# A change to a kernel

A Trainium2 kernel in raw Bass. Each change is traced through the code before it is run; then its result is given, and at the end why.

## The inputs

From the reference program:

~~~python
kernel_name = 'mk_recurrent_d2_jaxref_r8_e56ce1'
~~~

The reference program's inputs, by name, type and shape:

~~~text
L0_attn_x: float32 [4, 512, 128]
L0_attn_Wq: float32 [128, 128]
L0_attn_Wk: float32 [128, 128]
L0_attn_Wv: float32 [128, 128]
L0_attn_Wo: float32 [128, 128]
L0_attn_bo: float32 [128]
L0_attn_lambda_q1: float32 [8]
L0_attn_lambda_k1: float32 [8]
L0_attn_lambda_q2: float32 [8]
L0_attn_lambda_k2: float32 [8]
L0_attn_delta_gain: float32 [8]
L0_attn_cos_head_delta: float32 [8]
L0_attn_cos_logit_scale_raw: float32 []
L0_attn_subln_weight: float32 [16]
L0_ffn_Wqkv: float32 [384, 128]
L0_ffn_bqkv: float32 [384]
L0_ffn_Wo: float32 [128, 128]
L0_ffn_bo: float32 [128]
L0_ffn_g1: float32 [128]
L0_ffn_be1: float32 [128]
L0_ffn_g2: float32 [128]
L0_ffn_be2: float32 [128]
L0_ffn_Wg: float32 [8, 128]
L0_ffn_W1: float32 [8, 128, 512]
L0_ffn_b1: float32 [8, 512]
L0_ffn_W2: float32 [8, 512, 128]
L0_ffn_b2: float32 [8, 128]
L1_attn_in_proj_w: float32 [4, 512, 128]
L1_attn_conv_w: float32 [4, 256, 4]
L1_attn_conv_b: float32 [4, 256]
L1_attn_x_proj_w: float32 [4, 40, 256]
L1_attn_dt_proj_w: float32 [4, 256, 8]
L1_attn_dt_proj_b: float32 [4, 256]
L1_attn_A_log: float32 [4, 256, 16]
L1_attn_D: float32 [4, 256]
L1_attn_out_proj_w: float32 [4, 128, 256]
L1_ffn_router_w: float32 [8, 128]
L1_ffn_rg: float32 [8, 128, 512]
L1_ffn_ru: float32 [8, 128, 512]
L1_ffn_rd: float32 [8, 512, 128]
L1_ffn_sg: float32 [128, 1024]
L1_ffn_su: float32 [128, 1024]
L1_ffn_sd: float32 [1024, 128]
~~~

## The kernel

This version passes the check below. Parts that the changes do not touch are left out, as marked.

~~~python
import concourse.bass as bass
from concourse import mybir
from contextlib import ExitStack
fp32 = mybir.dt.float32
bf16 = mybir.dt.bfloat16
u32 = mybir.dt.uint32
ALU = mybir.AluOpType
ACT = mybir.ActivationFunctionType
AX = mybir.AxisListType
P = 128
B, N, D = 4, 512, 128
T = B * N
# ... lines 13 to 32 left out
def build_stages(nc, A, out):
    keep = ExitStack()
    with keep:
        def sb(stack, name, shape, dtype=fp32):
            return stack.enter_context(nc.sbuf_tensor(name, shape, dtype))
# ... lines 38 to 53 left out
        with keep0:
# ... lines 55 to 402 left out
            with st2:
# ... lines 404 to 438 left out
                sem = lambda name: st2.enter_context(nc.semaphore(name))
# ... lines 440 to 444 left out
                s_cst, s_ones, s_cum, s_rk, s_rows, s_zf, s_scat, s_dch = map(sem, ("consts2", "ones_ready2", "counts_ready", "ranks2", "rows_known2", "rows_cleared2", "scattered2", "vector_steps2"))
# ... lines 446 to 454 left out
                with nc.Block() as block:
# ... lines 456 to 469 left out
                    def _(sp):
# ... lines 471 to 485 left out
                        def turn(q, more):
# ... lines 487 to 506 left out
                    def _(pool):
# ... lines 508 to 535 left out
                        def turn(q, more):
                            for k in range(PER):
                                if k == 2 and more:
                                    pool.wait_ge(s_pvd, unit(q, 4))
                                    copy_v(q * 2 + 2, 0)
                                pool.wait_ge(s_dn, blk(q, k + 1))
                                gather_weights(q, q * PER + (k + AHEAD), k % 2, k + AHEAD)
                            if more:
                                pool.wait_ge(s_pvd, unit(q, 8))
                                copy_v(q * 2 + 3, 1)
# ... lines 546 to 551 left out
                    def _(pe):
# ... lines 553 to 608 left out
                        def turn(q, u):
                            pe.wait_ge(s_pvs, unit(q, u + 1))
                            for t in range(4):
                                last = nc.tensor.transpose(bank_pv[:, P * t:P * t + P], pvs[:, P * t:P * t + P], ident[:, :])
                            last.then_inc(s_pvt, 1)
# ... lines 614 to 746 left out
            with st3:
# ... lines 748 to 763 left out
                sem = lambda name: st3.enter_context(nc.semaphore(name))
# ... lines 765 to 886 left out
        with st4:
# ... lines 888 to 924 left out
            sem = lambda name: st4.enter_context(nc.semaphore(name))
# ... lines 926 to 935 left out
            with nc.Block() as block:
                @block.sync
                def _(sp):
# ... lines 939 to 961 left out
                    def turn(q, more):
                        for i in range(2):
                            if more:
                                sp.wait_ge(s_tc, at(q, 2, i + 1))
                                sp.wait_ge(s_clr, 1)
                                load_rows(q * 2 + (2 + i), i)
                            sp.wait_ge(s_ec, at(q, 2, i + 1))
                            sp.wait_ge(s_clr, 1)
                            for k in range(3):
                                n = min(P, CAP - P * k)
                                sp.dma_start(eo_dram[bass.ds((q * 2 + i) * CAP + P * k, n), :], eo[0:n, i, k, :]).then_inc(s_es[i], 16)
                            if more:
                                load_weights(q * 2 + (2 + i), i)
# ... lines 975 to 1000 left out
                def _(pe):
                    for s in (s_gu, s_od, s_tp, s_gu8, s_ed):
                        pe.sem_inc(s, LEAD)
                    mm = nc.tensor.matmul
# ... lines 1005 to 1061 left out
                def _(act):
# ... lines 1063 to 1080 left out
                    def experts(q, more):
                        for i in range(2):
# ... lines 1083 to 1094 left out
                            nc.scalar.activation(eo[0:CAP - 2 * P, i, 2, :], e_bank[0:CAP - 2 * P, 2, :], ACT.Copy).then_inc(s_ec, 1)
# ... lines 1096 to 1169 left out
        with st5:
            UN = 32
            DR, HR, MR, KR = 8, 8, 8, 4
            DIRECT = 3
            y_bank = [st5.enter_context(nc.psum_tensor(f"y_bank{i}", [P, 512], fp32)) for i in range(2)]
            dbx = [st5.enter_context(nc.psum_tensor(f"dbx{i}", [P, 512], fp32)) for i in range(3)]
            slots = st5.enter_context(nc.psum_tensor("slots", [P, 3, 512], fp32))
            slot = [slots[:, i, :] for i in range(3)]
            dt_dram = nc.dram_tensor("dt_turn", [2, 256, 512], fp32).ap()
# ... lines 1179 to 1189 left out
            dtr = sb(st5, "dtr", [P, 2, 8, 512])
            scaled = sb(st5, "scaled", [P, 2, 4, 8, 4, 32])
            Cc = sb(st5, "Cc", [P, 5, 512])
            Bb = sb(st5, "Bb", [P, 2, 512])
            BT = sb(st5, "BT", [P, 2, 4, 16])
            xc = sb(st5, "xc", [P, 2, 2, 512])
            du = sb(st5, "du", [P, 2, 2, 512])
            spread = sb(st5, "spread_sb", [P, 4, P])
            zs = sb(st5, "zs", [P, 2, 2, 512])
            dt = sb(st5, "dt", [P, 2, 512])
            duT = sb(st5, "duT", [P, 2, 4, 256])
            dbc = sb(st5, "dbc", [41, 512])
            dec = sb(st5, "decay", [P, DR, 512])
            hs = sb(st5, "hs", [P, HR, 512])
            hcm = sb(st5, "hcm", [P, MR, 512])
            hck = sb(st5, "hck", [P, KR, 512])
            back = dtr[:, 1, :, :].rearrange("p (b i) (t d) -> p b i t d", i=2, d=D)
            sem = lambda name: st5.enter_context(nc.semaphore(name))
            s_cst, s_wpre, s_wpost, s_wz, s_zero, s_neg = map(sem, ("consts5", "pre_weights", "post_weights", "z_weights", "w_dt_cleared", "a_steps"))
            s_xi, s_z, s_xp, s_btp, s_dtp, s_dup, s_op = map(sem, ("xi_in_psum", "z_in_psum", "xproj_in_psum", "bT_in_psum", "dt_in_psum", "duT_in_psum", "out_in_psum"))
            s_xc, s_zs, s_dbc, s_dut, s_bt, s_ab, s_ln, s_out = map(sem, ("xc_ready", "zs_ready", "dbc_ready", "duT_ready", "bT_ready", "abs_and_exp_ready", "softplus_log", "x_of_layer"))
            s_ac, s_dd = map(sem, ("a_and_d_of_layer", "d_diag_ready"))
            s_dt, s_dtc, s_dun, s_yv = map(sem, ("dt_in_psum_ready", "dt_copied", "du_ready", "yv_ready"))
            s_k = [sem(f"scaled_by_b{k}") for k in range(3)]
# ... lines 1214 to 1220 stand in the diff
            for p in range(UN):
                units.append((DIRECT, p // 4) if p % 4 == 3 else main[len(units) - p // 4])
            place = {x: p for p, x in enumerate(units)}
            order_in_main = {x: m for m, x in enumerate(main)}
            at = lambda l, n, per, k: l * (4 * per) + (per * n + k)
            by_parity = lambda l, n, per: l * (2 * per) + per * (n // 2 + 1)
            def wait(engine, semaphore, value):
                if not (isinstance(value, int) and value <= 0):
                    engine.wait_ge(semaphore, value)
            bank_of = [p % 3 for p in range(6)] + [0, 1] + [p % 3 for p in range(24)]
            freed_by = lambda p: max([q for q in range(p) if bank_of[q] == bank_of[p]] + [q - UN for q in range(UN) if bank_of[q] == bank_of[p]])
            first = lambda l, b: isinstance(l, int) and l == 0 and b == 0
# ... lines 1233 to 1241 left out
            with nc.Block() as block:
                @block.sync
                def _(sp):
                    def turn(semaphore, value):
                        if not (isinstance(value, int) and value <= 0):
                            sp.wait_ge(semaphore, value)
                            sp.sem_inc(s_turn, 1)
# ... lines 1249 to 1251 left out
                    def load_z_part(l):
                        sp.dma_start(w_in[:, 256:512], A["w_in"][bass.ds(l, 1), :, 256:512].rearrange("o p e -> p (o e)")).then_inc(s_wz, 16)
                    def load_pre(l):
                        one = lambda x: x[bass.ds(l, 1)]
                        sp.dma_start(w_xp[:, :, :], one(A["w_xp"]).rearrange("o p k e -> p (o k) e")).then_inc(s_wpre, 16)
                        sp.dma_start(w_dt[0:8, :], one(A["w_dt"]).rearrange("o p e -> p (o e)")).then_inc(s_wpre, 16)
                        sp.dma_start(w_dt[40:41, :].rearrange("o (h p) -> o h p", p=P), one(A["pre_cols"])[:, :, 2:4].rearrange("o p h -> o h p"), allow_slow_non_contiguous=True).then_inc(s_wpre, 16)
                        sp.dma_start(pre_cols[:, :], one(A["pre_cols"]).rearrange("o p e -> p (o e)")).then_inc(s_wpre, 16)
                    def load_post(l):
                        sp.dma_start(w_out[:, :, :], A["w_out"][bass.ds(l, 1)].rearrange("o p k e -> p (o k) e")).then_inc(s_wpost, 16)
                    def store_bc(l, n):
                        turn(s_dbc, at(l, n, 1, 1))
                        sp.dma_start(bc_dram[n % 2], dbc[8:40, :]).then_inc(s_bst, 16)
                        turn(s_bst, at(l, n, 16, 16))
# ... lines 1266 to 1268 left out
                    def spread_direct(l, n):
                        turn(s_hc, at(l, n - 1, UN, 0))
                        spread_rows(Bb[:, n % 2, :], n, 4 * DIRECT, s_c3[n % 2])
                        spread_rows(Cc[:, 3 + n % 2, :], n, 16 + 4 * DIRECT, s_c3[n % 2])
                    def spread_c(l, n, k):
                        turn(s_hc, at(l, n - 1, UN, weighed(k, 7)))
                        spread_rows(Cc[:, k, :], n, 16 + 4 * k, s_cb[k])
# ... lines 1276 to 1293 stand in the diff
                        if b == 0:
                            turn(s_wc, l * 4 + 4)
                            load_x_part(l + 1)
                        if b == 3:
                            turn(s_z, at(l, 3, 2, 2))
# ... lines 1299 to 1306 left out
                        if b == 0 and not first(l, b):
                            turn(s_op, at(l, 0, 1, 0))
                            load_post(l)
                        spread_c(l, b + 1, 1)
                    sp.wait_ge(s_zero, 1)
                    load_pre(0)
                    sp.dma_start(a_all[:, :, :], A["a_log"]).then_inc(s_cst, 16)
                    sp.dma_start(d_all[:, :, :], A["d_col"].rearrange("l p h -> p l h")).then_inc(s_cst, 16)
                    sp.dma_start(fold[:, :], A["fold"]).then_inc(s_cst, 16)
                    sp.dma_start(spread[:, :, :], A["spread"]).then_inc(s_cst, 16)
# ... lines 1317 to 1337 stand in the diff
                def _(pool):
                    nc.gpsimd.memset(w_dt[:, :], 0.0).then_inc(s_zero, 1)
                    def gather(t):
# ... lines 1341 to 1343 left out
                    def scale_by_b(l, n, x):
                        j, kk = x % 4, x // 4
                        if x == 0:
                            wait(pool, s_bx, at(l, n - 1, UN, last_of(2) + 1))
                            pool.wait_ge(s_bt, at(l, n, 1, 1))
                            pool.wait_ge(s_dut, at(l, n, 1, 1))
                            pool.sem_inc(s_turn, 1)
                        nc.gpsimd.tensor_scalar(scaled[:, (n + 1) % 2, kk, :, j, :], duT[:, n % 2, kk, :].rearrange("p (g c) -> p g c", c=32),
                                                BT[:, n % 2, kk, 4 + j:5 + j], 1.0, ALU.mult, ALU.mult).then_inc(s_k[1], 1)
                    def weigh(l, b, p):
                        k, g = units[p]
                        pool.wait_ge(s_sc, at(l, b, UN, p + 1))
                        if k == DIRECT:
                            wait(pool, s_fk, at(l, b, 2, g // 4))
                            if g == 0:
                                pool.wait_ge(s_c3[b % 2], by_parity(l, b, 128))
                            nc.gpsimd.tensor_tensor(hck[:, g % KR, :], hs[:, p % HR, :], Cc[:, 3 + b % 2, :], ALU.mult).then_inc(s_hc, 1)
                        else:
                            m, q = order_in_main[k, g], place[k, g - 1]
                            if m % 4 == 1:
                                wait(pool, s_fm, at(l, b, 6, m // 4 - 1))
# ... lines 1365 to 1368 left out
                    def make_tap(l, tap):
# ... lines 1370 to 1372 left out
                        nc.gpsimd.tensor_tensor(w_tap[:, tap, :], w_in[:, 0:256], conv_row[:, tap, :], ALU.mult).then_inc(s_wc, 1)
                    def step(l, b):
                        for p in range(UN):
                            if units[p][0] == DIRECT or units[p][1] % 2 == 1:
                                weigh(l, b, p)
                            if p < 4:
                                for x in range(4 * p, 4 * p + 4) if first(l, b) else (8 + 2 * p, 9 + 2 * p):
                                    scale_by_b(l, b, x)
                            if first(l, b) and p in (4, 6, 8, 10):
                                gather(12 + (p - 4) // 2)
                            if p >= 28:
                                for x in (2 * (p - 28), 2 * (p - 28) + 1):
                                    scale_by_b(l, b + 1, x)
                            if b == 2 and p in (6, 8, 10, 12):
                                make_tap(l, (p - 6) // 2)
                    for b in range(3):
# ... lines 1389 to 1398 stand in the diff
                def _(pe):
                    mm = nc.tensor.matmul
                    def xi(l, n, h, taps, dst=slot):
                        if taps[0] == 0:
                            if h == 1:
                                pe.wait_ge(s_wc, layer(l, n) * 4 + 4)
                                if n >= 4:
                                    pe.wait_ge(s_out, at(l, n - 4, 1, 1))
                                else:
                                    wait(pe, s_out, at(l, n, 1, 1) - 4)
                                if dst is slot:
                                    wait(pe, s_dut, at(l, n, 1, 0))
                        for d in taps:
                            last = mm(dst[h][:, d:512], w_tap[:, 3 - d, P * h:P * h + P], XT[:, n % 4, 0:512 - d], start=(d == 0), stop=(d == 3))
                        if taps[-1] == 3:
                            last.then_inc(s_xi, 1)
                    def z(l, n, h):
                        wait(pe, s_wz, layer(l, n) * 16)
                        pe.wait_ge(s_dut, at(l, n, 1, 1))
                        if h == 1:
                            wait(pe, s_out, at(l, n, 1, -1))
                        elif not first(l, n):
                            pe.wait_ge(s_xc, at(l, n + 1, 2, 2))
                        e = 256 + P * h
                        mm(slot[2 * h][:, :], w_in[:, e:e + P], XT[:, n % 4, :], start=True, stop=True).then_inc(s_z, 1)
                    def x_proj(l, n, h):
                        if h == 0:
                            if not first(l, n):
                                pe.wait_ge(s_zs, at(l, n - 1, 1, 1))
                            pe.wait_ge(s_xc, at(l, n, 2, 2))
                            pe.wait_ge(s_wpre, layer(l, n) * 64 + 64)
                        last = mm(slot[2][0:40, :], w_xp[:, h, :], xc[:, n % 2, h, :], start=(h == 0), stop=(h == 1))
                        if h == 1:
                            last.then_inc(s_xp, 1)
                    def turn_b(l, n):
                        pe.wait_ge(s_dbc, at(l, n, 1, 1))
                        for kk in range(4):
                            last = mm(slot[2][:, 40 * kk:40 * kk + 40], dbc[0:40, P * kk:P * kk + P], ident[0:40, 0:40], start=True, stop=True)
                        last.then_inc(s_btp, 1)
                    def dt_proj(l, n, h):
                        pe.wait_ge(s_dbc, at(l, n, 1, 1))
                        pe.wait_ge(s_one, 1)
                        mm(slot[h][:, :], w_dt[:, P * h:P * h + P], dbc[:, :], start=True, stop=True).then_inc(s_dtp, 1)
                    def turn_du(l, n, h):
                        if h == 1:
                            pe.wait_ge(s_bt, at(l, n, 1, 1))
                            wait(pe, s_out, at(l, n - 1, 1, 0))
                        else:
                            pe.wait_ge(s_dtc, at(l, n, 1, 2))
                        pe.wait_ge(s_dun, at(l, n, 2, h + 1))
                        for kk in range(4):
                            last = nc.tensor.transpose(slot[2 * h][:, P * kk:P * kk + P], du[:, n % 2, h, P * kk:P * kk + P], ident[:, :])
                        last.then_inc(s_dup, 1)
                    def out_proj(l, b, h):
                        if h == 0:
                            if not (isinstance(l, int) and (l, b) == (3, 3)):
                                pe.wait_ge(s_bt, at(l, b, 1, 3))
                            wait(pe, s_out, at(l, b, 1, 0))
                            pe.wait_ge(s_yv, at(l, b, 2, 2))
                            pe.wait_ge(s_wpost, l * 16 + (0 if b < 0 else 16))
                        last = mm(slot[2][:, :], w_out[:, h, :], zs[:, b % 2, h, :], start=(h == 0), stop=(h == 1))
                        if h == 1:
                            last.then_inc(s_op, 1)
                    def input_of(l, b, p):
                        k, g = units[p]
                        if g == 0:
                            if k == DIRECT:
# ... lines 1466 to 1471 stand in the diff
                        else:
                            for kk in range(4):
                                last = nc.tensor.transpose(dbx[bank_of[p]][:, P * kk:P * kk + P], scaled[:, (b + k) % 2, kk, g, :, :].rearrange("p j c -> p (j c)"), ident[:, :])
                            last.then_inc(s_bx, 1)
                    def start_y(l, b, h):
                        if h == 0:
                            pe.wait_ge(s_dd, l * 2 + 2)
                        wait(pe, s_yv, at(l, b, 2, h - 1))
                        for q in range(4):
                            c = slice(32 * q, 32 * q + 32)
                            last = mm(y_bank[h][c, :], d_diag[:, h, c], xc[:, b % 2, h, :], start=True, stop=False, tile_position=(0, 32 * q), skip_group_check=True)
                        last.then_inc(s_ys, 1)
                    def fold_quad(l, b, k, h):
                        pe.wait_ge(s_hc, at(l, b, UN, weighed(k, 4 * h + 3)))
                        for q in range(4):
                            g = 4 * h + q
                            src = hck[:, g % KR, :] if k == DIRECT else hcm[:, order_in_main[k, g] % MR, :]
                            last = mm(y_bank[h][32 * q:32 * q + 32, :], fold[:, :], src, start=False, stop=((k, h) in ((DIRECT - 1, 0), (DIRECT, 1))), tile_position=(0, 32 * q), skip_group_check=True)
                        last.then_inc(s_fk if k == DIRECT else s_fm, 1)
                    def step(l, b):
# ... lines 1492 to 1536 stand in the diff
                    for h in range(2):
                        x_proj(0, 0, h)
                    turn_b(0, 0)
                    for h in range(2):
                        dt_proj(0, 0, h)
# ... lines 1542 to 1556 stand in the diff
                        out_proj(3, 3, h)
                @block.scalar
                def _(act):
                    def silu_xi(l, n, src=slot):
                        act.wait_ge(s_wpre, layer(l, n) * 64 + 64)
                        wait(act, s_ys, at(l, n - 1, 2, 0))
                        for h in (1, 0):
                            act.wait_ge(s_xi, at(l, n, 2, 2 - h))
                            nc.scalar.activation(xc[:, n % 2, h, :], src[h][:, :], ACT.Silu, bias=pre_cols[:, h:h + 1]).then_inc(s_xc, 1)
                    def silu_z(l, b):
                        wait(act, s_op, at(l, b, 1, -1))
                        act.wait_ge(s_z, at(l, b, 2, 2))
                        nc.scalar.activation(zs[:, b % 2, :, :], slots[:, 0:3:2, :], ACT.Silu).then_inc(s_zs, 1)
                    def copy_dbc(l, n):
                        wait(act, s_bst, at(l, n, 16, 0))
                        act.wait_ge(s_one, 1)
                        act.wait_ge(s_xp, at(l, n, 1, 1))
                        nc.scalar.activation(dbc[0:40, :], slot[2][0:40, :], ACT.Copy).then_inc(s_dbc, 1)
                    def copy_dut(l, n):
                        wait(act, s_k[1], at(l, n - 1, 16, 0))
                        act.wait_ge(s_dup, at(l, n, 2, 2))
                        nc.scalar.activation(duT[:, n % 2, :, :].rearrange("p k (h c) -> p h k c", c=P), slots[:, 0:3:2, :].rearrange("p h (k c) -> p h k c", c=P), ACT.Copy).then_inc(s_dut, 1)
                    def copy_bt(l, n):
                        wait(act, s_k[1], at(l, n - 1, 16, 0))
# ... lines 1581 to 1587 stand in the diff
                        act.wait_ge(s_dun, at(l, n, 2, 2))
                        nc.scalar.activation(dt[:, :, :], slots[:, 0:2, :], ACT.Copy).then_inc(s_dtc, 1)
                    def copy_first_dt(h):
                        act.wait_ge(s_dun, h + 1)
                        nc.scalar.activation(dt[:, h, :], slot[h][:, :], ACT.Copy).then_inc(s_dtc, 1)
                    def exp_dt(l, n):
                        act.wait_ge(s_ab, at(l, n, 2, 1))
                        nc.scalar.activation(dt[:, :, :], dt[:, :, :], ACT.Exp, scale=-1.0).then_inc(s_ab, 1)
# ... lines 1596 to 1598 left out
                    def copy_out(l, b):
                        act.wait_ge(s_op, at(l, b, 1, 1))
                        nc.scalar.activation(XT[:, b % 4, :], slot[2][:, :], ACT.Copy).then_inc(s_out, 1)
                    def scale_by_b(l, n, k, x):
                        j, kk = x % 4, x // 4
                        if x == 0:
                            if k == 0:
                                wait(act, s_bx, at(l, n - 1, UN, last_of(1) + 1))
                                act.wait_ge(s_bt, at(l, n, 1, 1))
                                act.wait_ge(s_dut, at(l, n, 1, 1))
                            else:
                                act.wait_ge(s_bx, at(l, n, UN, last_of(0) + 1))
                        nc.scalar.activation(scaled[:, (n + k) % 2, kk, :, j, :], duT[:, n % 2, kk, :].rearrange("p (g c) -> p g c", c=32),
                                             ACT.Copy, scale=BT[:, n % 2, kk, 4 * k + j:4 * k + j + 1]).then_inc(s_k[k], 1)
                    def d_of_layer(l):
                        wait(act, s_ys, at(l, 0, 2, 0))
                        nc.scalar.activation(d_cur[:, :], d_all[:, bass.ds(l, 1), :].rearrange("p l h -> p (l h)"), ACT.Copy).then_inc(s_ac, 1)
                        act.wait_ge(s_ac, l * 2 + 2)
                        for h in range(2):
                            nc.scalar.activation(d_diag[:, h, :], ident[:, :], ACT.Copy, scale=d_cur[:, h:h + 1]).then_inc(s_dd, 1)
                    def a_of_layer(l):
                        wait(act, s_dec, at(l, 0, UN, 0))
                        nc.scalar.activation(a_cur[:, :], a_all[:, bass.ds(l, 1), :].rearrange("p l u -> p (l u)"), ACT.Copy).then_inc(s_ac, 1)
# ... lines 1622 to 1631 stand in the diff
                        n = b + 1
                        if b == 0:
                            a_of_layer(l)
                        for w in range(UN):
                            decay(l, b, w)
                            if w == 0 and not first(l, b):
# ... lines 1638 to 1668 stand in the diff
                    copy_bt(0, 0)
                    abs_dt(0, 0)
                    exp_dt(0, 0)
                    log_dt(0, 0)
                    for h in range(2):
                        copy_first_dt(h)
                    act.wait_ge(s_cst, 64)
                    flat = a_all[:, :, :].rearrange("p l u -> p (l u)")
                    nc.scalar.activation(flat, flat, ACT.Exp).then_inc(s_neg, 1)
                    act.wait_ge(s_neg, 1)
# ... lines 1679 to 1692 stand in the diff
                @block.vector
                def _(dve):
                    nc.vector.memset(dbc[32:41, :], 1.0).then_inc(s_one, 1)
                    for b in range(B):
                        nc.vector.memset(back[:, b, :, :, :], 0.0).then_inc(s_gz, 1)
                    TT = nc.vector.tensor_tensor
                    def make_dt(l, n, h):
                        if h == 0:
                            dve.wait_ge(s_ln, at(l, n, 1, 1))
                        nc.vector.scalar_tensor_tensor(slot[h][:, :], slot[h][:, :], 0.0, dt[:, h, :], ALU.max, ALU.add).then_inc(s_dt, 1)
                    def make_du(l, n, h):
                        if h == 0:
                            wait(dve, s_bx, at(l, n - 1, UN, 0))
                        dve.wait_ge(s_dt, at(l, n, 2, h + 1))
                        dve.wait_ge(s_xc, at(l, n, 2, 2))
                        TT(du[:, n % 2, h, :], slot[h][:, :], xc[:, n % 2, h, :], ALU.mult).then_inc(s_dun, 1)
# ... lines 1709 to 1714 left out
                    def mix(b):
                        dve.wait_ge(s_gath[b], 16 * 2 * 4)
                        for i in range(2):
                            for t in range(4):
                                row = GATE[:, 4 * b + t, :]
                                last = nc.vector.scalar_tensor_tensor(row, back[:, b, i, t, :], share[:, i, 4 * b + t:4 * b + t + 1], row, ALU.mult, ALU.add)
                            last.then_inc(s_fin, 1)
                            dve.wait_ge(s_fin, 2 * b + i + 1)
                    def times_b(l, b, g):
                        p = place[DIRECT, g]
                        if g == 0:
                            dve.wait_ge(s_c3[b % 2], by_parity(l, b, 128))
                        dve.wait_ge(s_bx, at(l, b, UN, p + 1))
                        TT(dbx[bank_of[p]][:, :], dbx[bank_of[p]][:, :], Bb[:, b % 2, :], ALU.mult).then_inc(s_mul, 1)
                    def scan(l, b, p):
                        k, g = units[p]
                        dve.wait_ge(s_dec, at(l, b, UN, p + 1))
                        if k == DIRECT:
# ... lines 1733 to 1735 left out
                        wait(dve, s_hc, at(l, b, UN, hc_after[p - HR] if p >= HR else hc_after[p - HR + UN] - UN))
                        nc.vector.tensor_tensor_scan(hs[:, p % HR, :], dec[:, p % DR, :], dbx[bank_of[p]][:, :], 0.0, ALU.mult, ALU.add).then_inc(s_sc, 1)
                    def step(l, b):
                        n = b + 1
                        for u in range(UN):
# ... lines 1741 to 1766 stand in the diff
                        gate_y(3, 3, h)
        st6 = ExitStack()
        with st6:
            X = sb(st6, "X6", [P, NT, D])
            bank = [st6.enter_context(nc.psum_tensor(f"s6_bank{i}", [P, 4, D], fp32)) for i in range(4)]
            sem = lambda name: st6.enter_context(nc.semaphore(name))
            s_g6 = sem("gate_ready")
            s_t6, s_r6, s_o6 = map(sem, ("s_by_token", "x_steps", "x_transfers"))
# ... lines 1775 to 1802 left out
def laid_out(i):
# ... lines 1804 to 1810 left out
    spread = np.stack([(np.arange(128)[:, None] == 32 * j + part[None] % 32) for j in range(4)], 1).astype(np.float32)
    a = {
# ... lines 1813 to 1832 left out
        "spread": spread, "fold": np.tile(np.eye(32, dtype=np.float32), (4, 1)),
# ... lines 1834 to 1850 left out
~~~

## The check

Each version is built for the chip and then run in the instruction-level simulator with its race detector on. The run must end, and the outputs must be finite and agree with the reference within bounds. A version can fail by a data race, a semaphore race, a deadlock, NaN or inf, wrong values, a read of memory that it has not written, or a refusal by the build. The simulator fills memory that was never written with NaN and refuses most reads of bytes that still belong to an earlier tile.

## Change 1, to the kernel above

~~~diff
--- before.py
+++ after.py
@@ -1214,7 +1214,7 @@
             s_bx, s_mul, s_dec, s_sc, s_hc, s_ys, s_fm, s_fk = map(sem, ("dbx_in_psum", "dbx_times_b", "decay_ready", "scan_done", "hc_ready", "y_started", "hcm_folded", "hck_folded"))
             s_bst, s_dst, s_cb, s_c3 = sem("bc_stored"), sem("dt_stored"), [sem(f"c_spread{k}") for k in range(3)], [sem(f"b3_c3_spread{i}") for i in range(2)]
             s_dtr = [sem(f"dt_spread{i}") for i in range(2)]
-            s_gz, s_fin, s_turn, s_one = map(sem, ("rows_cleared5", "mixture_steps", "turns_taken", "ones_row"))
+            s_gz, s_fin, s_turn, s_one, s_dsp, s_dcp = map(sem, ("rows_cleared5", "mixture_steps", "turns_taken", "ones_row", "first_dt_spread", "first_dtr_ready"))
             s_gath = [sem(f"rows_back{b}") for b in range(B)]
             main = [(k, g) for k in range(DIRECT) for g in range(8)]
             units = []
@@ -1276,18 +1276,12 @@
                     def spread_dt(l, n):
                         turn(s_dtc, at(l, n, 1, 2))
                         sp.dma_start(dt_dram[n % 2].rearrange("(h p) t -> p h t", p=P), dt[:, :, :]).then_inc(s_dst, 16)
-                        turn(s_dst, at(l, n, 16, 32))
+                        turn(s_dst, at(l, n, 16, 0))
                         turn(s_dec, at(l, n - 1, UN, 0))
                         if first(l, n - 1):
                             turn(s_fin, 8)
                         for j in range(4):
                             sp.dma_start(dtr[32 * j:32 * j + 32, n % 2, :, :], dt_dram[n % 2].rearrange("(g c) t -> c g t", c=32)).then_inc(s_dtr[n % 2], 16)
-                    def spread_first_dt(h):
-                        turn(s_dtc, h + 1)
-                        sp.dma_start(dt_dram[0, P * h:P * h + P, :], dt[:, h, :]).then_inc(s_dst, 16)
-                        turn(s_dst, 16 * h + 16)
-                        for j in range(4):
-                            sp.dma_start(dtr[32 * j:32 * j + 32, 0, 4 * h:4 * h + 4, :], dt_dram[0, P * h:P * h + P, :].rearrange("(g c) t -> c g t", c=32)).then_inc(s_dtr[h], 16)
                     def step(l, b):
                         if not first(l, b):
                             spread_c(l, b, 2)
@@ -1317,21 +1311,19 @@
                     load_post(0)
                     store_bc(0, 0)
                     spread_direct(0, 0)
-                    for h in range(2):
-                        spread_first_dt(h)
                     for k in range(DIRECT):
                         spread_c(0, 0, k)
                     for b in range(4):
                         step(0, b)
-                    with sp.Fori(1, 4) as l:
+                    for l in range(1, 4):
                         for b in range(4):
                             step(l, b)
                     sp.wait_ge(s_cb[0], 64 * 17)
                     sp.wait_ge(s_cb[1], 64 * 17)
                     sp.wait_ge(s_cb[2], 64 * 16)
                     sp.wait_ge(s_c3[0], 128 * 9)
-                    sp.wait_ge(s_dtr[0], 64 * 9)
-                    sp.wait_ge(s_dtr[1], 64 * 9)
+                    sp.wait_ge(s_dtr[0], 64 * 8)
+                    sp.wait_ge(s_dtr[1], 64 * 8)
                     sp.wait_ge(s_wz, 16 * 4)
                     sp.wait_ge(s_wpre, 64 * 5)
                 @block.gpsimd
@@ -1389,10 +1381,16 @@
                         pool.wait_ge(s_gz, b + 1)
                         for t in range(4 * b, 4 * b + 4):
                             gather(t)
+                        if b == 1:
+                            pool.wait_ge(s_bt, 1)
+                            pool.wait_ge(s_dut, 1)
+                            for x in range(10, 16):
+                                nc.gpsimd.tensor_scalar(scaled[:, 0, x // 4, :, x % 4, :], duT[:, 0, x // 4, :].rearrange("p (g c) -> p g c", c=32),
+                                                        BT[:, 0, x // 4, x % 4:x % 4 + 1], 1.0, ALU.mult, ALU.mult).then_inc(s_k[0], 1)
                     pool.wait_ge(s_gz, 4)
                     for b in range(4):
                         step(0, b)
-                    with pool.Fori(1, 4) as l:
+                    for l in range(1, 4):
                         for b in range(4):
                             step(l, b)
                 @block.tensor
@@ -1466,6 +1464,8 @@
                                 pe.wait_ge(s_dun, at(l, b, 2, 2))
                             else:
                                 pe.wait_ge(s_k[k], at(l, b, 16, 16))
+                        if first(l, b) and p == 0:
+                            pe.wait_ge(s_dcp, 8)
                         wait(pe, s_sc, at(l, b, UN, freed_by(p) + 1))
                         if k == DIRECT:
                             mm(dbx[bank_of[p]][:, :], spread[:, g % 4, :], du[:, b % 2, g // 4, :], start=True, stop=True).then_inc(s_bx, 1)
@@ -1492,45 +1492,41 @@
                         n = b + 1
                         for v in range(UN):
                             input_of(l, b, v)
-                            if v == 0 and not first(l, b):
-                                z(l, b, 0)
-                            if v in (3, 4):
-                                x_proj(l, n, v - 3)
-                            if v == 6:
+                            if v in (1, 2):
+                                x_proj(l, n, v - 1)
+                            if v == 4:
                                 turn_b(l, n)
-                            if v in (7, 8):
-                                dt_proj(l, n, v - 7)
+                            if v in (5, 6):
+                                dt_proj(l, n, v - 5)
                             if not first(l, b):
-                                if v == 5:
+                                if v == 0:
+                                    fold_quad(l, b - 1, 2, 0)
+                                if v == 7:
                                     fold_quad(l, b - 1, 2, 1)
-                                if v == 6:
+                                if v == 8:
                                     fold_quad(l, b - 1, DIRECT, 1)
-                                if v in (13, 14):
-                                    out_proj(l, b - 1, v - 13)
-                            if v in (10, 11):
-                                start_y(l, b, v - 10)
-                            if v == 12:
+                                if v in (14, 15):
+                                    out_proj(l, b - 1, v - 14)
+                            if v in (10, 12):
+                                start_y(l, b, (v - 10) // 2)
+                            if v == 13:
                                 fold_quad(l, b, 0, 0)
-                            if v in (15, 16):
-                                turn_du(l, n, v - 15)
-                            if v == 17:
+                            if v == 16:
                                 fold_quad(l, b, 0, 1)
+                            if v in (17, 18):
+                                turn_du(l, n, v - 17)
+                            if v == 19:
+                                fold_quad(l, b, DIRECT, 0)
                             if v == 20:
-                                fold_quad(l, b, DIRECT, 0)
-                            if v == 21:
                                 fold_quad(l, b, 1, 0)
-                            if v in (18, 19, 22, 23):
-                                tap = (18, 19, 22, 23).index(v)
-                                xi(l, b + 2, 1, (tap,))
-                            if v in (24, 25, 28, 29):
-                                tap = (24, 25, 28, 29).index(v)
-                                xi(l, b + 2, 0, (tap,))
-                            if v == 27:
+                            if v in (21, 22, 23, 24):
+                                xi(l, b + 2, 1, (v - 21,))
+                            if v in (25, 27, 28, 29):
+                                xi(l, b + 2, 0, ((25, 27, 28, 29).index(v),))
+                            if v == 26:
                                 fold_quad(l, b, 1, 1)
-                            if v == 30:
-                                z(l, n, 1)
-                            if v == 31:
-                                fold_quad(l, b, 2, 0)
+                            if v in (30, 31):
+                                z(l, n, 31 - v)
                     every = (0, 1, 2, 3)
                     for h in (1, 0):
                         xi(0, 0, h, every)
@@ -1542,15 +1538,20 @@
                     xi(0, 1, 1, every, y_bank)
                     for h in range(2):
                         turn_du(0, 0, h)
+                    pe.wait_ge(s_cst, 64)
+                    for g in range(8):
+                        pe.wait_ge(s_dtc, g // 4 + 1)
+                        wait(pe, s_dcp, g - 2)
+                        mm(dbx[g % 3][:, :], spread[:, g % 4, :], dt[:, g // 4, :], start=True, stop=True).then_inc(s_dsp, 1)
                     xi(0, 1, 0, every, y_bank)
                     for h in (1, 0):
                         z(0, 0, h)
-                    pe.wait_ge(s_cst, 64)
                     for b in range(4):
                         step(0, b)
-                    with pe.Fori(1, 4) as l:
+                    for l in range(1, 4):
                         for b in range(4):
                             step(l, b)
+                    fold_quad(3, 3, 2, 0)
                     fold_quad(3, 3, 2, 1)
                     fold_quad(3, 3, DIRECT, 1)
                     for h in range(2):
@@ -1581,7 +1582,7 @@
                         act.wait_ge(s_btp, at(l, n, 1, 1))
                         nc.scalar.activation(BT[:, n % 2, :, :], slot[2][:, 0:160].rearrange("p (k c) -> p k c", c=40)[:, :, 8:24], ACT.Copy).then_inc(s_bt, 1)
                     def abs_dt(l, n):
-                        wait(act, s_dst, at(l, n, 16, 16) if not first(l, n) else 0)
+                        wait(act, s_dst, at(l, n - 1, 16, 0))
                         act.wait_ge(s_dtp, at(l, n, 2, 2))
                         nc.scalar.activation(dt[:, :, :], slots[:, 0:2, :], ACT.Abs).then_inc(s_ab, 1)
                     def copy_dt(l, n):
@@ -1622,10 +1623,10 @@
                         act.wait_ge(s_ac, l * 2 + 1)
                     def decay(l, b, p):
                         k, g = units[p]
-                        if p == 0:
-                            act.wait_ge(s_dtr[b % 2], by_parity(l, b, 64) + 64 * (b % 2))
-                        if first(l, b) and (k, g) == (0, 4):
-                            act.wait_ge(s_dtr[1], 64)
+                        if first(l, b):
+                            act.wait_ge(s_dcp, g + 1)
+                        elif p == 0:
+                            act.wait_ge(s_dtr[b % 2], by_parity(l, b, 64) - 64 * (1 - b % 2))
                         wait(act, s_sc, at(l, b, UN, p - DR + 1))
                         nc.scalar.activation(dec[:, p % DR, :], dtr[:, b % 2, g, :], ACT.Exp, scale=a_cur[:, 4 * g + k:4 * g + k + 1]).then_inc(s_dec, 1)
                     def step(l, b):
@@ -1638,31 +1639,31 @@
                                 silu_xi(l, n)
                                 silu_z(l, b)
                                 act.preload_act_table_set("natural_log_exp_and_others")
-                            if b == 0 and w == 3:
+                            if b == 0 and w == 6:
                                 d_of_layer(l)
+                            if w == 3:
+                                copy_dbc(l, n)
                             if w == 5:
-                                copy_dbc(l, n)
+                                copy_bt(l, n)
                             if w == 8:
-                                copy_bt(l, n)
-                            if w == 11:
                                 abs_dt(l, n)
-                            if w == 12:
+                            if w == 9:
                                 exp_dt(l, n)
-                            if w == 13:
+                            if w == 10:
                                 log_dt(l, n)
-                            if w == 17:
+                            if w == 15:
                                 copy_dt(l, n)
-                            if w == 19:
+                            if w == 18 and not first(l, b):
+                                copy_out(l, b - 1)
+                            if w == 21:
                                 copy_dut(l, n)
                             if w in last_scales:
                                 for x in last_scales[w]:
                                     scale_by_b(l, b, 2, x)
-                            if w == 16 and not first(l, b):
-                                copy_out(l, b - 1)
                             if 22 <= w < 30:
                                 for x in (2 * (w - 22), 2 * (w - 22) + 1):
                                     scale_by_b(l, n, 0, x)
-                    last_scales = {14: (0, 1, 2), 15: (3, 4, 5), 16: (6, 7), 17: (8, 9), 18: (10, 11), 19: (12, 13), 21: (14, 15)}
+                    last_scales = {12: (0, 1), 13: (2, 3), 14: (4, 5), 16: (6, 7), 17: (8, 9), 19: (10, 11, 12), 20: (13, 14, 15)}
                     silu_xi(0, 0)
                     act.preload_act_table_set("natural_log_exp_and_others")
                     copy_dbc(0, 0)
@@ -1679,14 +1680,14 @@
                     nc.scalar.activation(flat, flat, ACT.Copy, scale=-1.0).then_inc(s_neg, 1)
                     act.wait_ge(s_neg, 2)
                     copy_dut(0, 0)
-                    for x in range(8):
+                    for x in range(10):
                         scale_by_b(0, 0, 0, x)
                     silu_xi(0, 1, y_bank)
                     silu_z(0, 0)
                     act.preload_act_table_set("natural_log_exp_and_others")
                     for b in range(4):
                         step(0, b)
-                    with act.Fori(1, 4) as l:
+                    for l in range(1, 4):
                         for b in range(4):
                             step(l, b)
                     copy_out(3, 3)
@@ -1741,26 +1742,25 @@
                             if u % 4 == 3:
                                 times_b(l, b, u // 4)
                             scan(l, b, u)
-                            if u == 7 and not first(l, b):
+                            if u == 8 and not first(l, b):
                                 for h in range(2):
                                     gate_y(l, b - 1, h)
-                            if u in (11, 12):
-                                make_dt(l, n, u - 11)
-                                make_du(l, n, u - 11)
+                            if u in (9, 10):
+                                make_dt(l, n, u - 9)
+                                make_du(l, n, u - 9)
                             if first(l, b) and u in (4, 15):
                                 mix(2 if u == 4 else 3)
-                    mix(0)
                     for h in range(2):
                         make_dt(0, 0, h)
                         make_du(0, 0, h)
-                    mix(1)
-                    dve.wait_ge(s_dut, 1)
-                    for x in range(8, 16):
-                        nc.vector.tensor_scalar(scaled[:, 0, x // 4, :, x % 4, :], duT[:, 0, x // 4, :].rearrange("p (g c) -> p g c", c=32),
-                                                BT[:, 0, x // 4, x % 4:x % 4 + 1], 1.0, ALU.mult, ALU.mult).then_inc(s_k[0], 1)
+                    for g in range(8):
+                        dve.wait_ge(s_dsp, g + 1)
+                        nc.vector.tensor_copy(dtr[:, 0, g, :], dbx[g % 3][:, :]).then_inc(s_dcp, 1)
+                    for b in range(2):
+                        mix(b)
                     for b in range(4):
                         step(0, b)
-                    with dve.Fori(1, 4) as l:
+                    for l in range(1, 4):
                         for b in range(4):
                             step(l, b)
                     for h in range(2):
~~~

### Trace

1. Hunks in order.
- New semaphores s_dsp and s_dcp.
- SP: spread_first_dt goes; the s_dst threshold in spread_dt falls by 16; Fori becomes a Python range; the closing s_dtr waits go from 64*9 to 64*8.
- Pool: scale items x = 10..15 of scaled[:,0] come in during the prologue (s_k[0]).
- PE: input_of(0,0,0) waits s_dcp 8; the step schedule is rearranged; z(l,n,0) moves from v == 0 of the following step to v == 31; eight matmuls spread dt into the dbx banks; fold_quad(3,3,2,0) is added after the loop.
- ACT: abs_dt's s_dst threshold, decay's s_dcp/s_dtr waits, step positions, last_scales, and a prologue scale range of 10.
- DVE: gate_y at u == 8, make_dt/make_du at 9 and 10, eight copies into dtr[:,0], mixes after them, the old scale loop removed.

2. s_dst. Its only remaining stores are spread_dt's, one per n from 1, 16 each. The first, n = 1, waits at(0,1,16,0) = 16, which is right; n = 2 waits 32. abs_dt(0,2) waits at(0,1,16,0) = 16, the store of n = 1. abs_dt(0,1) waits nothing on s_dst, but now PE reads dt in the spread. It does wait s_dtp at(0,1,2,2) = 4, from a dt_proj issued after those matmuls; the Trainium skill's TensorE page states that matmuls start and complete in program order, so the dt reads are finished.

3. s_dtr. Loads for n = 1..16 give eight of each parity, so 64*8 is the final value. decay at (0,1): by_parity = 64, met by n = 1. At (0,2): 128 - 64 = 64, met by n = 2. At (1,0): 192 - 64 = 128, met by n = 2 and 4. These agree.

4. New spread. Is dbx reuse guarded? `wait(pe, s_dcp, g - 2)`: g = 3 reuses bank 0 and waits 1, the copy of g = 0; g = 7 waits 5, the copy of g = 4. DVE waits s_dsp g+1 before each copy. PE writes one bank while DVE reads another. input_of(0,0,0) waits s_dcp 8, so the main use starts with every bank free. The operands are fp32 SBUF, and the output is one 512-column bank. dt is written before `pe.wait_ge(s_dtc, g // 4 + 1)` and spread before s_cst 64. The copies write dtr[:,0], while back lies in dtr[:,1], so the gathers are not hit. decay waits s_dcp g+1 on the first step.

5. Split of the scales. ACT does x = 0..9 and pool 10..15, sixteen increments in all; input_of waits s_k[0] at 16, so every item is needed. Pool waits s_bt 1 and s_dut 1 before it reads BT and duT. It has issued the gathers for mix(0) and mix(1) before that wait, so DVE's mixes are not starved.

6. Prologue cycle? PE turn_du(0,0,0) waits s_dtc 2, from ACT copy_first_dt after make_du on DVE, which now comes ahead of the mixes. The spread then feeds the DVE copies, then xi(0,1,0) feeds silu_xi(0,1). No loop closes.

7. A step's early and middle slots. x_proj at v 1-2 waits s_zs, from ACT w 0. copy_dbc at w 3 feeds turn_b at v 4 and copy_bt at w 5. dt_proj at v 5-6 feeds abs/exp/log at w 8-10, then make_dt at u 9-10, then copy_dt at w 15, then turn_du at v 17-18. out_proj at v 14 waits s_yv, from gate_y at u 8, whose printed feeding folds end at v 8. copy_out at w 18 satisfies turn_du h = 1's s_out wait. copy_dut at w 21 satisfies xi's s_dut wait at v 21. Scale k = 2 at w 12 waits s_bx for unit (0,7), which is p = 9, issued at v 9. Each wait is met by something issued sooner or on a free engine.

8. z(l,n,0) at v == 31. Slot 0 holds xi(b+2, 0), written at v 25..29, so z must wait for silu_xi(b+2): `elif not first(l, n): pe.wait_ge(s_xc, at(l, n + 1, 2, 2))`. Trip (0,0): z(0,1,0) waits at(0,2,2,2) = 6. s_xc is 4 after the prologue's two silu_xi calls. ACT reaches step (0,1), does decay(0,1,0) (needs scan count 25; input_of(31) is already issued) and, at w == 0, silu_xi(0,2) takes s_xc to 6. Its s_xi wait is met by v 29 and its s_ys wait by this step's start_y. So PE waits for the next ACT step but is released.

9. Middle trip (1,3): z(1,4,0) waits 8 + 10 = at(1,5,2,0) plus 2, i.e. 20. ACT step (2,0) runs silu_xi(2,1), index 9, bringing s_xc to 20. Released as well.

10. Last trip (3,3): n = 4, z(3,4,0) waits at(3,5,2,2) = 24 + 10 + 2 = 36. Who can give 36? silu_xi adds 2 per call: prologue silu_xi(0,0) and silu_xi(0,1) make 4; the step calls it at w == 0 `not first(l, b)`, 15 of 16 steps, making 30 more. The total is 34, the last call being silu_xi(3,4). After its loop ACT runs only `copy_out(3, 3)`. Every printed increment of s_xc stands in silu_xi.

11. Does a condition skip this z? `if v in (30, 31): z(l, n, 31 - v)` has no guard on the last step, and first(3,4) is false. In the former order z(l,b,0) at step (3,3) waited at(3,4,2,2) = 34, exactly the final count, and of the two halves of z only z(3,4,1), whose wait is on s_out, ran ahead for the nonexistent block. Moving h = 0 one step earlier raises the last request by 2 with no producer.

12. Consequence. PE's queue stops at v == 31 of step (3,3). fold_quad(3,3,2,0), fold_quad(3,3,2,1), the DIRECT fold and out_proj(3,3) lie behind it. gate_y(3,3) cannot get its folds, and ACT's copy_out(3,3) waits s_op for ever.

13. Remaining places. With l an int, wait skips only values of 0 or less, and out_proj's exception for (3,3) is met only by the closing call, since steps pass b - 1. d_of_layer at w 6 precedes start_y at v 10. The body of layer and part of SP's step are not printed; neither adds an s_xc increment that the printed lines show.

14. Weighing. The prologue handshake and the semaphore rebasings hold. The s_xc threshold of 36 against a maximum of 34 is unmet on every schedule, so the run is forecast to hang in the last step of the last layer, with no earlier fault found.

Verdict before the run: it deadlocks (chance of passing: 4 in 100).

### Result

The version deadlocked.

~~~text
DeadlockException: Deadlock detected!
simulate(): machine quiescent with 41 timeline(s) still parked — deadlock:
  core 0 I-10430: parked on SemWait { wait: SyncWait { sync_type: semaphore, id: 210, ant_name: Some("xc_ready"), wait_mode: sem_ge_imm, wait_value: Some(36), wait_reg: None }, receive_overhead_ns: 29 }
  core 0 I-12651: parked on SemWait { wait: SyncWait { sync_type: semaphore, id: 209, ant_name: Some("out_in_psum"), wait_mode: sem_ge_imm, wait_value: Some(16), wait_reg: None }, receive_overhead_ns: 8 }
  core 0 I-15276: parked on SemWait { wait: SyncWait { sync_type: semaphore, id: 233, ant_name: Some("hcm_folded"), wait_mode: sem_ge_imm, wait_value: Some(96), wait_reg: None }, receive_overhead_ns: 11 }
[cut]
~~~

## Trying a fix

Steps 10 and 11 found it: `xc_ready` parked at 36 is z(3,4,0) against 34 increments; `out_in_psum` 16 and `hcm_folded` 96 wait behind it. The message is cut. No block follows (3,3), so neither half of that z should be issued.

~~~diff
--- before.py
+++ after.py
@@ -1526,5 +1526,5 @@
                             if v == 26:
                                 fold_quad(l, b, 1, 1)
-                            if v in (30, 31):
+                            if v in (30, 31) and (l, b) != (3, 3):
                                 z(l, n, 31 - v)
                     every = (0, 1, 2, 3)
~~~

Fifteen steps plus the prologue still bring s_z to 32, the value SP and silu_z(3,3) need. The tensor queue then reaches the closing folds, whose count is 96, and out_proj, which brings s_op to 16. The s_dut and s_out waits that go are repeated by xi and out_proj. What remains is a race or wrong value that the hang hid, perhaps in left-out lines; this is less likely than a pass. Chance of passing: 88 in 100.

The patched version stopped with an error in the simulator.

~~~text
RuntimeError: Attempt to update semaphore #138 x_transfers but uncleared and last updated by block_stored0
~~~

### A second try, on top of the first

The hang is gone; a second fault that it hid now shows. The message says that `x_transfers` got number 138 while the count of `block_stored0` still stood in it. The deadlock message numbered `out_in_psum` 209, `xc_ready` 210 and `hcm_folded` 233, and counting the printed names from these puts `s_gath` at 250 to 253. The four of stage 6 then need 254 to 257, and a core has 256 semaphores. Before the change `s_gath` ended at 251 and stage 6 at 255. So `s_dsp` and `s_dcp` most likely push the last two names onto used, uncleared numbers. This repair gives both numbers back and keeps the handshakes: the copies can count on `s_gz` after its four memsets, the spreads on `s_one` after its one.

~~~diff
--- before.py
+++ after.py
@@ -1215,5 +1215,5 @@
             s_bst, s_dst, s_cb, s_c3 = sem("bc_stored"), sem("dt_stored"), [sem(f"c_spread{k}") for k in range(3)], [sem(f"b3_c3_spread{i}") for i in range(2)]
             s_dtr = [sem(f"dt_spread{i}") for i in range(2)]
-            s_gz, s_fin, s_turn, s_one, s_dsp, s_dcp = map(sem, ("rows_cleared5", "mixture_steps", "turns_taken", "ones_row", "first_dt_spread", "first_dtr_ready"))
+            s_gz, s_fin, s_turn, s_one = map(sem, ("rows_cleared5", "mixture_steps", "turns_taken", "ones_row"))
             s_gath = [sem(f"rows_back{b}") for b in range(B)]
             main = [(k, g) for k in range(DIRECT) for g in range(8)]
@@ -1466,5 +1466,5 @@
                                 pe.wait_ge(s_k[k], at(l, b, 16, 16))
                         if first(l, b) and p == 0:
-                            pe.wait_ge(s_dcp, 8)
+                            pe.wait_ge(s_gz, 12)
                         wait(pe, s_sc, at(l, b, UN, freed_by(p) + 1))
                         if k == DIRECT:
@@ -1542,6 +1542,6 @@
                     for g in range(8):
                         pe.wait_ge(s_dtc, g // 4 + 1)
-                        wait(pe, s_dcp, g - 2)
-                        mm(dbx[g % 3][:, :], spread[:, g % 4, :], dt[:, g // 4, :], start=True, stop=True).then_inc(s_dsp, 1)
+                        pe.wait_ge(s_gz, g + 2)
+                        mm(dbx[g % 3][:, :], spread[:, g % 4, :], dt[:, g // 4, :], start=True, stop=True).then_inc(s_one, 1)
                     xi(0, 1, 0, every, y_bank)
                     for h in (1, 0):
@@ -1625,5 +1625,5 @@
                         k, g = units[p]
                         if first(l, b):
-                            act.wait_ge(s_dcp, g + 1)
+                            act.wait_ge(s_gz, g + 5)
                         elif p == 0:
                             act.wait_ge(s_dtr[b % 2], by_parity(l, b, 64) - 64 * (1 - b % 2))
@@ -1755,6 +1755,6 @@
                         make_du(0, 0, h)
                     for g in range(8):
-                        dve.wait_ge(s_dsp, g + 1)
-                        nc.vector.tensor_copy(dtr[:, 0, g, :], dbx[g % 3][:, :]).then_inc(s_dcp, 1)
+                        dve.wait_ge(s_one, g + 2)
+                        nc.vector.tensor_copy(dtr[:, 0, g, :], dbx[g % 3][:, :]).then_inc(s_gz, 1)
                     for b in range(2):
                         mix(b)
~~~

Stage 5 takes as many semaphores as in the passing kernel, so stage 6 should end at 255 again. The vector queue raises `s_gz` in order, 4 then 8 more; the tensor queue raises `s_one` only after `dt_proj` has waited for its 1, so older waits keep their meaning. Risks are a left-out use of either count, a numbering that differs from the one inferred, and wrong values found only at the end; a pass is likelier. Chance of passing: 84 in 100.

The patched version passed the check.

Without z(3,4), the run got as far as a semaphore of stage 6; with the counts folded into `s_gz` and `s_one`, the check passed. The patched version was not run on a chip. Both faults are cured and the schedule kept. The first three spreads now also wait for memsets, which they do not need. The second try inferred the numbering; stage 6 is partly left out. Dropping z(3,4,1) as well was not tested alone; its own wait could be met.

## Why change 1 failed

The rule is the code's arithmetic: a threshold must not exceed what its producers supply. Before the change the caller protected the wait in `z`: z(l, b, 0) ran at v == 0 of the step itself, so the last request was z(3,3,0) for at(3,4,2,2) = 34, exactly the total.

The same wait would hang a chip, though none was run: the Trainium skill's hang-debugging page lists unsatisfiable semaphore waits as a usual cause of hangs.

The second fault has another rule. A new semaphore takes a number from a fixed supply, the 256 on the core by the Trainium skill's quick reference, of which some are reserved, and the simulator refuses an update to a number that still holds another name's count. By the second try's count, stage 6 had just fitted before the change.

The trace in hindsight. The forecast was right, and by the right cause. Step 10 decided it; step 8 had first shown that each z at v == 31 depends on the next ACT step, and step 11 that no condition skips the last one. The trace missed the second fault: step 1 lists `s_dsp` and `s_dcp`, but no step counts the semaphores, and the hang hid the refusal in stage 6. Step 1 also has a false detail: the s_dst threshold in `spread_dt` falls by 32, not 16, since `at(l, n, 16, 32)` becomes `at(l, n, 16, 0)`; step 2 uses the right values, so the verdict is untouched. The rebasings and the prologue handshake that step 14 accepts are borne out by the pass, the handshake with its counts moved to `s_gz` and `s_one`. Step 7 leaned on `gate_y`, whose body is left out, and on `last_of`; step 3 on SP calls not printed.

To carry over. When a software-pipelined call moves into an earlier step, recompute its semaphore threshold on the final trip and compare it with the total increments, since the step that would supply the last one may not exist. When a change adds semaphores, count them against the supply through the last stage, or see that a number taken a second time is cleared first.
